# Swapping the first two query chunks' bf16 splits between the Vector engine and GpSimd, with the second key slot's ones fill moved to GpSimd

A Trainium2 kernel in raw Bass, reviewed for correctness before it was run.

## The reference

~~~python
import numpy as np
import jax
import jax.numpy as jnp
def _softmax(x, axis=-1):
    return jax.nn.softmax(x, axis=axis)
def _gelu(x):
    return jax.nn.gelu(x, approximate=True)
def _silu(x):
    return jax.nn.silu(x)
def _sigmoid(x):
    return jax.nn.sigmoid(x)
def _layernorm(x, axis=-1, eps=1e-05):
    m = jnp.mean(x, axis=axis, keepdims=True)
    v = jnp.var(x, axis=axis, keepdims=True)
    return (x - m) / jnp.sqrt(v + eps)
def _scatter_add(tgt, idx, src, axis=0):
    return tgt.at[idx].add(src)
def _segment_sum(src, seg, n):
    return jax.ops.segment_sum(src, seg, n)
kernel_name = 'mk_seq_postln_d1_jaxref_r8_77414c'
def setup_inputs(seed: int=0):
    np.random.seed(seed)
    _w = jnp.asarray
    def _L0_attn_setup():
        import math
        import jax, jax.numpy as jnp
        import numpy as np
        EMBED_DIM = 128
        NUM_HEADS = 16
        HEAD_DIM = EMBED_DIM // NUM_HEADS
        def _xavier(key, fan_in, fan_out):
            lim = math.sqrt(6.0 / (fan_in + fan_out))
            return jax.random.uniform(key, (fan_out, fan_in), jnp.float32, -lim, lim)
        key = jax.random.key(seed)
        kx, kq, kk, kv, ko = jax.random.split(key, 5)
        B, L = (4, 256)
        x = jax.random.normal(kx, (B, L, EMBED_DIM), jnp.float32)
        return {'x': x, 'wq': _xavier(kq, EMBED_DIM, EMBED_DIM), 'bq': jnp.zeros((EMBED_DIM,), jnp.float32), 'wk': _xavier(kk, EMBED_DIM, EMBED_DIM), 'bk': jnp.zeros((EMBED_DIM,), jnp.float32), 'wv': _xavier(kv, EMBED_DIM, EMBED_DIM), 'bv': jnp.zeros((EMBED_DIM,), jnp.float32), 'wo': _xavier(ko, EMBED_DIM, EMBED_DIM), 'bo': jnp.zeros((EMBED_DIM,), jnp.float32)}
    _L0_attn_in = _L0_attn_setup()
    def _L0_ffn_setup():
        import jax, jax.numpy as jnp
        import numpy as np
        D_IN, D_HID = (128, 512)
        def _ternary(key, shape):
            return jax.random.randint(key, shape, -1, 2).astype(jnp.float32)
        def _tlin(x, w, s):
            return jnp.einsum('bsi,oi->bso', x, w) * s
        key = jax.random.key(seed)
        ks = jax.random.split(key, 12)
        inv = lambda fan: 1.0 / np.sqrt(fan).astype(np.float32)
        return {'x': jax.random.normal(ks[0], (4, 256, D_IN), dtype=jnp.float32), 'w1_w': _ternary(ks[1], (D_HID, D_IN)), 'w1_s': jax.random.uniform(ks[2], (D_HID,), dtype=jnp.float32) * inv(D_IN), 'w2_w': _ternary(ks[3], (D_HID, D_IN)), 'w2_s': jax.random.uniform(ks[4], (D_HID,), dtype=jnp.float32) * inv(D_IN), 'h1_w': _ternary(ks[5], (D_HID, D_HID)), 'h1_s': jax.random.uniform(ks[6], (D_HID,), dtype=jnp.float32) * inv(D_HID), 'h2_w': _ternary(ks[7], (D_HID, D_HID)), 'h2_s': jax.random.uniform(ks[8], (D_HID,), dtype=jnp.float32) * inv(D_HID), 'w3_w': _ternary(ks[9], (D_IN, D_HID)), 'w3_s': jax.random.uniform(ks[10], (D_IN,), dtype=jnp.float32) * inv(D_HID)}
    _L0_ffn_in = _L0_ffn_setup()
    _d = {'L0_attn_x': _L0_attn_in['x'], 'L0_attn_wq': _L0_attn_in['wq'], 'L0_attn_bq': _L0_attn_in['bq'], 'L0_attn_wk': _L0_attn_in['wk'], 'L0_attn_bk': _L0_attn_in['bk'], 'L0_attn_wv': _L0_attn_in['wv'], 'L0_attn_bv': _L0_attn_in['bv'], 'L0_attn_wo': _L0_attn_in['wo'], 'L0_attn_bo': _L0_attn_in['bo'], 'L0_ffn_w1_w': _L0_ffn_in['w1_w'], 'L0_ffn_w1_s': _L0_ffn_in['w1_s'], 'L0_ffn_w2_w': _L0_ffn_in['w2_w'], 'L0_ffn_w2_s': _L0_ffn_in['w2_s'], 'L0_ffn_h1_w': _L0_ffn_in['h1_w'], 'L0_ffn_h1_s': _L0_ffn_in['h1_s'], 'L0_ffn_h2_w': _L0_ffn_in['h2_w'], 'L0_ffn_h2_s': _L0_ffn_in['h2_s'], 'L0_ffn_w3_w': _L0_ffn_in['w3_w'], 'L0_ffn_w3_s': _L0_ffn_in['w3_s']}
    _x0 = _d['L0_attn_x']
    _d['L0_attn_x'] = jax.random.normal(jax.random.fold_in(jax.random.key(seed), 1), (2, 1024, 128), dtype=_x0.dtype)
    del _x0
    return _d
def reference(L0_attn_x, L0_attn_wq, L0_attn_bq, L0_attn_wk, L0_attn_bk, L0_attn_wv, L0_attn_bv, L0_attn_wo, L0_attn_bo, L0_ffn_w1_w, L0_ffn_w1_s, L0_ffn_w2_w, L0_ffn_w2_s, L0_ffn_h1_w, L0_ffn_h1_s, L0_ffn_h2_w, L0_ffn_h2_s, L0_ffn_w3_w, L0_ffn_w3_s):
    def _L0_attn_ref(x, wq, bq, wk, bk, wv, bv, wo, bo):
        import math
        import jax, jax.numpy as jnp
        import numpy as np
        EMBED_DIM = 128
        NUM_HEADS = 16
        HEAD_DIM = EMBED_DIM // NUM_HEADS
        def _xavier(key, fan_in, fan_out):
            lim = math.sqrt(6.0 / (fan_in + fan_out))
            return jax.random.uniform(key, (fan_out, fan_in), jnp.float32, -lim, lim)
        B, L, D = x.shape
        H, Dh = (NUM_HEADS, HEAD_DIM)
        def proj(w, b):
            return (jnp.einsum('bld,ed->ble', x, w) + b).reshape(B, L, H, Dh).transpose(0, 2, 1, 3)
        q, k, v = (proj(wq, bq), proj(wk, bk), proj(wv, bv))
        scale = 1.0 / math.sqrt(H)
        scores = jnp.einsum('bhqd,bhkd->bhqk', q, k) * scale
        attn = jax.nn.softmax(scores, axis=-1)
        out = jnp.einsum('bhqk,bhkd->bhqd', attn, v)
        out = out.transpose(0, 2, 1, 3).reshape(B, L, D)
        return jnp.einsum('bld,ed->ble', out, wo) + bo
    def _L0_ffn_ref(x, w1_w, w1_s, w2_w, w2_s, h1_w, h1_s, h2_w, h2_s, w3_w, w3_s):
        import jax, jax.numpy as jnp
        import numpy as np
        D_IN, D_HID = (128, 512)
        def _ternary(key, shape):
            return jax.random.randint(key, shape, -1, 2).astype(jnp.float32)
        def _tlin(x, w, s):
            return jnp.einsum('bsi,oi->bso', x, w) * s
        h = jax.nn.silu(_tlin(x, w1_w, w1_s)) * _tlin(x, w2_w, w2_s)
        h = jax.nn.gelu(_tlin(h, h1_w, h1_s), approximate=False)
        h = jax.nn.gelu(_tlin(h, h2_w, h2_s), approximate=False)
        return _tlin(h, w3_w, w3_s)
    x = L0_attn_x
    x = _layernorm(x + _L0_attn_ref(x, L0_attn_wq, L0_attn_bq, L0_attn_wk, L0_attn_bk, L0_attn_wv, L0_attn_bv, L0_attn_wo, L0_attn_bo), axis=-1)
    x = _layernorm(x + _L0_ffn_ref(x, L0_ffn_w1_w, L0_ffn_w1_s, L0_ffn_w2_w, L0_ffn_w2_s, L0_ffn_h1_w, L0_ffn_h1_s, L0_ffn_h2_w, L0_ffn_h2_s, L0_ffn_w3_w, L0_ffn_w3_s), axis=-1)
    return x
_drawn_inputs = setup_inputs
def setup_inputs(seed=0):
    import zlib
    import numpy as np
    out = dict(_drawn_inputs(seed))
    spreads = {'L0_attn_bq': (0.0, 0.8),
     'L0_attn_bk': (0.0, 0.8),
     'L0_attn_bv': (0.0, 0.1),
     'L0_attn_bo': (0.0, 0.1)}
    factors = {'L0_ffn_w1_w': 8.0,
     'L0_ffn_w1_s': 8.0,
     'L0_ffn_w2_w': 8.0,
     'L0_ffn_w2_s': 8.0,
     'L0_ffn_h1_w': 8.0,
     'L0_ffn_h1_s': 8.0,
     'L0_ffn_h2_w': 8.0,
     'L0_ffn_h2_s': 8.0,
     'L0_ffn_w3_w': 8.0,
     'L0_ffn_w3_s': 8.0}
    for name, (base, spread) in spreads.items():
        noise = np.random.default_rng([zlib.crc32(name.encode()), seed]).standard_normal(out[name].shape)
        drawn = base * np.exp(spread * noise) if base else spread * noise
        out[name] = jnp.asarray(drawn.astype(out[name].dtype))
    for name, factor in factors.items():
        out[name] = (out[name] * factor).astype(out[name].dtype)
    return out
~~~

## The kernel before

This version passed the check below.

Parts that the change does not touch are left out, as marked.

~~~python
from contextlib import ExitStack
import concourse.bass as bass
from concourse import mybir
ALU = mybir.AluOpType
ACT = mybir.ActivationFunctionType
AX = mybir.AxisListType
F32 = mybir.dt.float32
BF16 = mybir.dt.bfloat16
P = 128
B, L, D = 2, 1024, 128
H, DH = 16, 8
HID = 512
TOK = B * L
SCALE = 1.0 / H ** 0.5
EPS = 1e-5
C = 512
NC_ = TOK // C
HG = 4
NG = H // HG
G_ALL = B * NG
QC = L // C
U_ALL = G_ALL * QC
KT = L // P
PARTS = 3
ROWS = DH * PARTS * PARTS
MROWS = ROWS + PARTS
QT = C // P
TURNS = HG * QT
LEAD = 7
TSTEP = 5
PER = 4
STEPS = PER * KT
ITERS = U_ALL // PER
LOAD_INC = [16 * (PARTS + 1), 16 * PARTS]
STORE_INC = 16 * PARTS
MROW_INC = 16
MT = HID // P
TILES = C // P
ST_BANK = [0, 1, 7, 1]
MAX_BANK, PV_BANK, T_BANK = 2, 6, 7
JOB_BANKS = [0, 1, 6, 7]
WO_BANK, X1T_BANK, INEXACT_BANK = [2, 3, 6, 7], [5, 4, 6, 7], 4
GATE_BANK, GELU_BANK, W3_BANK = 0, 4, 0
SLICE = {"w1": 0, "w2": 1, "h1": 2, "h2": 2 + MT, "w3": 2 + 2 * MT}
SLICES = 3 + 2 * MT
WINDOWS = (2, 3, 4, 2)
FLAGGED = 8
ORDER = [("gate", 0), ("gate", 1), ("h1", 0), ("h1", 1), ("gate", 2), ("gate", 3)]
ORDER += [("h1", c) for c in (2, 3)] + [("h2", c) for c in range(NC_)]
RING = 4
MOVES = [(0, 0, 8), (1, 0, 6), (1, 6, 7), (1, 7, 8)]
MOVED = [16 * HG * NG, 16 * HG * (NG - 1), 16 * HG, 16 * HG]
PIECES = [(3, 0, 2), (3, 2, 4)]
DVE_JOBS = [0, 1, 3]
JOBS = [("k", 0), ("k", 1), ("q", 0), ("q", 1), ("k", 2), ("k", 3), ("q", 2), ("q", 3)]
def build(nc, xT, x, wqT, wkT, wvT, woT, bq, bk, bv, bo, w1T, w2T, h1T, h2T, w3T,
          w1s, w2s, h1s, h2s, w3s, k_dram, q_dram, den_dram, out):
    with ExitStack() as ctx:
        def sb(name, shape, dt=F32):
            return ctx.enter_context(nc.sbuf_tensor(name, shape, dt))
        def sem(name):
            return ctx.enter_context(nc.semaphore(name))
        xT_sb = sb("xT_sb", [P, TOK])
        xres = sb("xres", [P, TOK // P, D])
        wq_sb, wk_sb, wv_sb = (sb(f"w{n}_sb", [P, D]) for n in "qkv")
        wo_sb = wq_sb
        w_sb = sb("w_sb", [P, SLICES, HID])
        w_first = sb("w_first", [P, SLICES, HID], BF16)
        w_more = w_sb[:, :, :].rearrange("p n c -> p (n c)").bitcast(BF16)\
            .rearrange("p (n a c) -> p n a c", a=2, c=HID)
        w_left = sb("w_left", [P, HID])
        bq_sb, bk_sb = sb("bq_sb", [P, 1]), sb("bk_sb", [P, 1])
        bv_bc, bo_bc, s3_bc = (sb(n, [P, D]) for n in ("bv_bc", "bo_bc", "s3_bc"))
        s_sb = {n: sb(f"{n}_sb", [P, MT]) for n in ("w1s", "w2s", "h1s", "h2s")}
        ident, ident_bf = sb("ident", [P, P]), sb("ident_bf", [P, P], BF16)
        arena = [sb(f"arena{n}", [P, PARTS * MT * TOK], BF16) for n in range(2)]
        hid = [a[:, :].rearrange("p (i m t) -> p i m t", i=PARTS, m=MT) for a in arena]
        qk = arena[0][:, 0:4 * HG * L]
        qx = qk[:, 0:2 * HG * L].rearrange("p (s c h t) -> p s c h t", s=2, c=QC, h=HG)
        kx = qk[:, 2 * HG * L:4 * HG * L].rearrange("p (s h t) -> p s h t", s=2, h=HG)
        proj = arena[0][:, 4 * HG * L:].bitcast(F32).rearrange("p (n c) -> p n c", c=C)
        attn = arena[1][:, 0:2 * U_ALL * C].bitcast(F32).rearrange("p (u c) -> p u c", c=C)
        probs = arena[1][:, 2 * U_ALL * C:].bitcast(F32).rearrange("p (s h c) -> p s h c", s=2, h=HG)
        prt = sb("prt", [P, 2 * PARTS * TOK], BF16)
        part = {n: prt[:, a * PARTS * TOK:(a + 1) * PARTS * TOK].rearrange("p (i t) -> p i t", i=PARTS)
                for a, n in enumerate("qk")}
        den = prt[:, 0:2 * TOK].bitcast(F32)
        x1T = prt[:, 2 * TOK:5 * TOK].rearrange("p (i t) -> p i t", i=PARTS)
        gate = prt[:, 5 * TOK:6 * TOK].bitcast(F32).rearrange("p (s c) -> p s c", s=2)
        attn_c = xT_sb
        den_c = [sb(f"den_c{n}", [P, 16 * k]) for n, k in enumerate((8, 6, 1, 1))]
        v_sb = sb("v_sb", [P, G_ALL, KT, HG * DH])
        v_pad = sb("v_pad", [P, 2, KT, HG, 32])
        negmax = sb("negmax", [P, 2, TURNS])
        zeros = sb("zeros", [P, TURNS])
        mrest = sb("mrest", [P, TURNS])
        mpart = sb("mpart", [P, 2, P // TURNS, TURNS], BF16)
        mT = sb("mT", [P, 2, P], BF16)
        x1 = v_sb[:, :, :, :].rearrange("p g k e -> p (g k e)").rearrange("p (t d) -> p t d", d=D)
        hf = sb("hf", [P, RING, C])
        nonzero = hf[:, :, :].rearrange("p n c -> p (n c)").bitcast(BF16)\
            .rearrange("p (n c) -> p n c", c=HID)
        ones = sb("ones", [P, 1], BF16)
        inexact = sb("inexact", [1, 1], mybir.dt.int32)
        z = sb("z", [P, 2, TILES, D])
        xr = z[:, :, :, :].rearrange("p s t d -> p s (t d)")
        any_more = sb("any_more", [1, 1])
        warmed = sb("warmed", [P, 1])
        stats, mv = sb("stats", [P, TILES, 6]), sb("mv", [P, 2, TILES, 2])
        veps, rstd, power = sb("veps", [P, 2, TILES]), sb("rstd", [P, 2, TILES]), sb("power", [P, TILES])
        ps = ctx.enter_context(nc.psum_tensor("ps", [P, 8, C], F32))
        ps_t = ps[:, T_BANK, :].bitcast(BF16)[:, 0:P]
        in_x = [sem(f"in_x{c}") for c in range(NC_)]
        in_k, in_q, in_v = sem("in_k"), sem("in_q"), sem("in_v")
        in_bk, in_bq = sem("in_bk"), sem("in_bq")
        in_mid = sem("in_mid")
        in_ffn = sem("in_ffn")
        zeros_set = sem("zeros_set")
        rows_set = sem("rows_set")
        ones_set = sem("ones_set")
        ident_ready = sem("ident_ready")
        job_done = sem("job_done")
        v_proj = sem("v_proj")
        proj_ready = sem("proj_ready")
        split_act = sem("split_act")
        split_dve = sem("split_dve")
        split_q0 = sem("split_q0")
        split_pool = sem("split_pool")
        v_ready = sem("v_ready")
        k_out = [sem(f"k_out{b}") for b in range(B)]
        q_out = [sem(f"q_out{c}") for c in range(NC_)]
        rows_in = [[sem(f"rows_in{s}{c}") for c in range(QC)] for s in range(2)]
        v_staged = sem("v_staged")
        max_scores = sem("max_scores")
        max_taken = sem("max_taken")
        msplit_step = sem("msplit_step")
        max_split = sem("max_split")
        max_turned = sem("max_turned")
        max_copied = sem("max_copied")
        mrow_in = [sem(f"mrow_in{s}") for s in range(2)]
        scores = sem("scores")
        exp_done = sem("exp_done")
        pv_done = sem("pv_done")
        unit_out = sem("unit_out")
        moved = [sem(f"moved{n}") for n in range(len(MOVES))]
        den_in = [sem(f"den_in{n}") for n in range(len(MOVES))]
        den_ready = sem("den_ready")
        den_out = sem("den_out")
        den_back = [sem(f"den_back{n}") for n in range(len(MOVES))]
        xres_ready = sem("xres_ready")
        in_w = sem("in_w")
        w_step = sem("w_step")
        flagged = sem("flagged")
        counted = sem("counted")
        inexact_set = sem("inexact_set")
        chunk_normed = sem("chunk_normed")
        wo_done = sem("wo_done")
        z_step = sem("z_step")
        z_ready = sem("z_ready")
        stats_ready = sem("stats_ready")
        var_ready = sem("var_ready")
        pow_step = sem("pow_step")
        rstd_ready = sem("rstd_ready")
        x1_ready = sem("x1_ready")
        x1_turned = sem("x1_turned")
        x1_split = sem("x1_split")
        x1T_ready = sem("x1T_ready")
        tile_mm = sem("tile_mm")
        tile_act = sem("tile_act")
        gated = sem("gated")
        part1 = sem("part1")
        left1 = sem("left1")
        part2 = sem("part2")
        hid_ready = sem("hid_ready")
        last_step = sem("last_step")
        last_ready = sem("last_ready")
        w3_done = sem("w3_done")
        out_ready = sem("out_ready")
        out_in = sem("out_in")
        block = ctx.enter_context(nc.Block())
        @block.sync
        def _(sp):
            xT_c = xT.rearrange("p (c t) -> c p t", c=NC_)
            sp.dma_start(xT_sb[:, 0:C], xT_c[0]).then_inc(in_x[0], 16)
            sp.dma_start(bk_sb[:], bk).then_inc(in_bk, 16)
            sp.dma_start(xT_sb[:, C:2 * C], xT_c[1]).then_inc(in_x[1], 16)
            sp.dma_start(bq_sb[:], bq).then_inc(in_bq, 16)
            sp.dma_start(wv_sb[:], wvT).then_inc(in_v, 16)
            for c in range(2, NC_):
                sp.dma_start(xT_sb[:, c * C:(c + 1) * C], xT_c[c]).then_inc(in_x[c], 16)
            sp.dma_start(bv_bc[:], bv.partition_broadcast(P)).then_inc(in_v, 16)
            def store_k(b, i):
                sp.dma_start(k_dram[i, :, b * NG:(b + 1) * NG].rearrange("d g h t -> (g h) d t"),
                             part["k"][:, i, b * L:(b + 1) * L]).then_inc(k_out[b], 16)
            def store_q(c, i):
                b, qc = c // QC, c % QC
                sp.dma_start(q_dram[i, :, qc, b * NG:(b + 1) * NG].rearrange("d g h t -> (g h) d t"),
                             part["q"][:, i, c * C:(c + 1) * C]).then_inc(q_out[c], 16)
            def load_k(g, slot):
                src = k_dram[:, :, bass.ds(g, 1)].rearrange("j d o h t -> o (j d) (h t)")
                sp.dma_start(kx[0:ROWS, slot].rearrange("r h t -> r (h t)"),
                             src.broadcast_to([PARTS, PARTS * DH, HG * L])).then_inc(rows_in[slot][0], 16)
            def load_q(g, slot, qc):
                for i in range(PARTS):
                    r = slice(DH * PARTS * i, DH * PARTS * (i + 1))
                    src = q_dram[i, :, qc, bass.ds(g, 1)].rearrange("d o h t -> o d (h t)")
                    sp.dma_start(qx[r, slot, qc].rearrange("r h t -> r (h t)"),
                                 src.broadcast_to([PARTS, DH, HG * C])).then_inc(rows_in[slot][qc], 16)
            def load_rows(g, slot):
                load_k(g, slot)
                load_q(g, slot, 0)
                load_q(g, slot, 1)
            def load_max(i, w):
                slot, qc = w // QC % 2, w % QC
                sp.wait_ge(max_copied, i * PER + w + 1)
                sp.dma_start(qx[ROWS:MROWS, slot, qc, :, :].rearrange("i h t -> i (h t)"),
                             mT[0:PARTS * TURNS, w % 2, :]).then_inc(mrow_in[w % 2], 16)
            sp.wait_ge(rows_set, 1)
            for i in range(PARTS):
                if i == 0:
                    sp.wait_ge(split_act, 2)
                else:
                    sp.wait_ge(split_dve, 4 + i)
                store_k(0, i)
            for i in range(PARTS):
                if i > 0:
                    sp.wait_ge(split_q0, 1 + i)
                else:
                    sp.wait_ge(split_act, 3)
                store_q(0, i)
            sp.wait_ge(k_out[0], STORE_INC)
            load_k(0, 0)
            sp.wait_ge(q_out[0], STORE_INC)
            load_q(0, 0, 0)
            sp.wait_ge(split_dve, 3 * 3)
            for i in range(PARTS):
                store_q(1, i)
            sp.wait_ge(q_out[1], STORE_INC)
            load_q(0, 0, 1)
            sp.wait_ge(rows_set, 2)
            load_rows(1, 1)
            load_max(0, 0)
            sp.wait_ge(split_pool, 2 * 3)
            for i in range(PARTS):
                store_k(1, i)
            for c in range(QC):
                sp.wait_ge(split_pool, (3 + c) * 3)
                for i in range(PARTS):
                    store_q(QC + c, i)
            sp.wait_ge(k_out[1], STORE_INC)
            for c in (2, 3):
                sp.wait_ge(q_out[c], STORE_INC)
            for dst, src in ((w_sb[:, SLICE["w1"], :], w1T), (w_sb[:, SLICE["w2"], :], w2T),
                             (w_sb[:, SLICE["h1"]:SLICE["h1"] + MT, :], h1T.rearrange("(k p) o -> p k o", p=P)),
                             (w_sb[:, SLICE["h2"]:SLICE["h2"] + MT, :], h2T.rearrange("(k p) o -> p k o", p=P)),
                             (w_sb[:, SLICE["w3"], :].rearrange("p (k o) -> p k o", k=MT),
                              w3T.rearrange("(k p) o -> p k o", p=P))):
                sp.dma_start(dst, src).then_inc(in_w, 16)
            with sp.Fori(0, ITERS - 1) as i:
                load_max(i, 1)
                load_max(i, 2)
                sp.wait_ge(scores, i * (STEPS * HG) + STEPS * HG // 2)
                load_rows(i * 2 + 2, 0)
                load_max(i, 3)
                load_max(i, 4)
                sp.wait_ge(scores, i * (STEPS * HG) + STEPS * HG)
                load_rows(i * 2 + 3, 1)
            sp.dma_start(xres[:], x.rearrange("(t p) d -> p t d", p=P)).then_inc(in_mid, 16)
            sp.dma_start(bo_bc[:], bo.partition_broadcast(P)).then_inc(in_mid, 16)
            sp.dma_start(wo_sb[:], woT).then_inc(in_mid, 16)
            for dst, src in ((s3_bc[:], w3s.partition_broadcast(P)),
                             (s_sb["w1s"][:], w1s), (s_sb["w2s"][:], w2s),
                             (s_sb["h1s"][:], h1s), (s_sb["h2s"][:], h2s)):
                sp.dma_start(dst, src).then_inc(in_ffn, 16)
            def gather(n):
                b, u0, u1 = MOVES[n]
                sp.wait_ge(unit_out, b * 8 + u1)
                for j in range(HG):
                    row = attn[32 * j + DH:32 * j + DH + 1, b * 8 + u0:b * 8 + u1, :]
                    sp.dma_start(den_c[n][32 * j:32 * j + 32, :],
                                 row.rearrange("o u c -> o (u c)").rearrange("o (x y) -> o x y", x=32))\
                      .then_inc(den_in[n], 16)
            def spread(n):
                b, u0, u1 = MOVES[n]
                sp.wait_ge(den_ready, n + 1)
# ... lines 286 to 330 left out
        def _(act):
# ... lines 332 to 338 left out
            for n, (name, c) in enumerate(JOBS):
# ... lines 340 to 345 left out
                nc.scalar.activation(part[name][:, 0, c * C:(c + 1) * C], proj[:, n, :],
                                     ACT.Copy).then_inc(split_act, 1)
            def exps(i, k, heads=range(HG)):
                for h in heads:
# ... lines 350 to 397 left out
                for n in range(len(tiles) + 2):
                    if n < len(tiles):
                        if n == arena_from:
                            for k in range(len(MOVES)):
                                act.wait_ge(moved[k], MOVED[k])
                                act.wait_ge(den_in[k], 64)
                        first(*tiles[n])
                    if 0 <= n - 1 < len(tiles):
                        second(*tiles[n - 1])
                    if n >= 2:
                        third(*tiles[n - 2])
                    if n + 1 < len(tiles) and tiles[n + 1][1] != tiles[n][1]:
                        warm(ACT.Silu if tiles[n + 1][1] == "gate" else ACT.Gelu)
            warm(ACT.Silu)
            act.wait_ge(in_ffn, 80)
            steps([(order, name, c, m) for order, (name, c) in enumerate(ORDER[0:6]) for m in range(MT)],
                  ORDER.index(("h1", 0)) * MT)
            warm(ACT.Gelu)
            with act.Fori(2, NC_) as c:
                steps([(c + 4, "h1", c, m) for m in range(MT)])
            with act.Fori(0, NC_ - 1) as c:
                steps([(c + 8, "h2", c, m) for m in range(MT)])
            last = (len(ORDER) - 1, "h2", NC_ - 1)
            for m in range(MT):
                first(*last, m)
                second(*last, m)
                if m > 0:
                    third(*last, m - 1)
        @block.gpsimd
        def _(pool):
            nc.gpsimd.memset(zeros[:], 0.0).then_inc(zeros_set, 1)
            nc.gpsimd.memset(ones[:], 1.0).then_inc(ones_set, 1)
            none = zeros[:, 0:1].broadcast_to([P, C])
            def split(n, steps, done):
                name, c = JOBS[n]
                at = slice(c * C, (c + 1) * C)
                pool.wait_ge(split_act, n + 1)
                nc.gpsimd.tensor_tensor(proj[:, n, :], proj[:, n, :], part[name][:, 0, at],
                                        ALU.subtract).then_inc(steps, 1)
                pool.wait_ge(steps, done + 1)
                nc.gpsimd.tensor_tensor(part[name][:, 1, at], proj[:, n, :], none, ALU.add).then_inc(steps, 1)
                pool.wait_ge(steps, done + 2)
                nc.gpsimd.tensor_tensor(part[name][:, 2, at], proj[:, n, :], part[name][:, 1, at],
                                        ALU.subtract).then_inc(steps, 1)
            nc.gpsimd.memset(ident[:], 1.0).then_inc(ident_ready, 1)
            pool.wait_ge(ident_ready, 1)
            nc.gpsimd.affine_select(out=ident[:], in_=ident[:], compare_op=ALU.is_equal, fill=0.0, base=0,
                                    pattern=[[-1, P]], channel_multiplier=1).then_inc(ident_ready, 1)
            pool.wait_ge(ident_ready, 2)
            nc.gpsimd.tensor_copy(ident_bf[:], ident[:]).then_inc(ident_ready, 1)
            split(2, split_q0, 0)
            nc.gpsimd.memset(power[:], -0.5).then_inc(ones_set, 1)
            nc.gpsimd.memset(v_pad[:], 1.0).then_inc(ones_set, 1)
            nc.gpsimd.memset(mpart[:], 0.0).then_inc(ones_set, 1)
            pool.wait_ge(ones_set, 4)
            def stage_v(g, slot):
                nc.gpsimd.tensor_copy(
                    v_pad[:, slot, :, :, 0:DH],
                    v_sb[:, :, :, :].rearrange("p g k (h d) -> p (g k) h d", h=HG)[:, bass.ds(g * KT, KT), :, :]
                ).then_inc(v_staged, 1)
            def split_max(i, w):
                m, parts = negmax[:, w % 2, :], mpart[:, w % 2, :, :]
                done = i * (3 * PER) + 3 * w
                pool.wait_ge(max_taken, i * (PER * TURNS) + w * TURNS + TURNS)
                nc.gpsimd.tensor_tensor(parts[:, 0, :], m, zeros[:], ALU.add).then_inc(msplit_step, 1)
                pool.wait_ge(msplit_step, done + 1)
                nc.gpsimd.tensor_tensor(mrest[:], m, parts[:, 0, :], ALU.subtract).then_inc(msplit_step, 1)
                pool.wait_ge(msplit_step, done + 2)
                nc.gpsimd.tensor_tensor(parts[:, 1, :], mrest[:], zeros[:], ALU.add)\
                  .then_inc(msplit_step, 1)
                pool.wait_ge(msplit_step, done + 3)
                nc.gpsimd.tensor_tensor(parts[:, 2, :], mrest[:], parts[:, 1, :], ALU.subtract)\
                  .then_inc(max_split, 1)
            split(4, split_pool, 0)
            split(5, split_pool, 3)
            pool.wait_ge(v_ready, 2)
            stage_v(0, 0)
            stage_v(1, 1)
            split_max(0, 0)
            split(6, split_pool, 6)
            split(7, split_pool, 9)
            pool.wait_ge(v_ready, NC_)
            def split_w(n):
                w, first, second, third = w_sb[:, n, :], w_first[:, n, :], w_more[:, n, 0, :], w_more[:, n, 1, :]
                nc.gpsimd.tensor_tensor(first, w, none, ALU.add).then_inc(w_step, 1)
                pool.wait_ge(w_step, n * 4 + 1)
                nc.gpsimd.tensor_tensor(w_left[:], w, first, ALU.subtract).then_inc(w_step, 1)
                pool.wait_ge(w_step, n * 4 + 2)
                nc.gpsimd.tensor_tensor(second, w_left[:], none, ALU.add).then_inc(w_step, 1)
                pool.wait_ge(w_step, n * 4 + 3)
                nc.gpsimd.tensor_tensor(third, w_left[:], second, ALU.subtract).then_inc(w_step, 1)
                pool.wait_ge(w_step, n * 4 + 4)
            with pool.Fori(0, ITERS - 1) as i:
                split_max(i, 1)
                split_max(i, 2)
                pool.wait_ge(pv_done, i * STEPS + STEPS // 2)
                stage_v(i * 2 + 2, 0)
                split_max(i, 3)
                split_max(i, 4)
                pool.wait_ge(pv_done, i * STEPS + STEPS)
                stage_v(i * 2 + 3, 1)
            def rstds(n, slot, k):
                pool.wait_ge(var_ready, n + 1)
                nc.gpsimd.tensor_scalar(veps[:, slot, 0:k], mv[:, slot, 0:k, 1], EPS, None, ALU.add)\
                  .then_inc(pow_step, 1)
                pool.wait_ge(pow_step, n + 1)
                nc.gpsimd.tensor_tensor(rstd[:, slot, 0:k], veps[:, slot, 0:k], power[:, 0:k], ALU.pow)\
                  .then_inc(rstd_ready, 1)
            def third_x1(c):
                pool.wait_ge(x1_split, 3 * c + 3)
                nc.gpsimd.tensor_tensor(x1T[:, 2, c * C:(c + 1) * C], xr[:, c % 2, :],
                                        x1T[:, 1, c * C:(c + 1) * C], ALU.subtract).then_inc(x1T_ready, 1)
            def thirds(order, name, c, tiles=MT):
                dst = hid[name == "h1"]
                for m in range(tiles):
                    pool.wait_ge(part2, order * MT + m + 1)
                    nc.gpsimd.tensor_tensor(dst[:, 2, m, bass.ds(c * C, C)], hf[:, m % RING, :],
                                            dst[:, 1, m, bass.ds(c * C, C)], ALU.subtract)\
                      .then_inc(hid_ready, 1)
            pool.wait_ge(in_w, 80)
            for w in range(PER):
                if w > 0:
                    split_max(ITERS - 1, w)
                if w == 1:
                    pool.wait_ge(in_mid, 48)
                    nc.gpsimd.tensor_tensor(xres[:], xres[:],
                                            bo_bc[:, :].unsqueeze(1).broadcast_to([P, TOK // P, D]),
                                            ALU.add).then_inc(xres_ready, 1)
                for n in range(sum(WINDOWS[0:w]), sum(WINDOWS[0:w + 1])):
                    split_w(n)
            for c in (0, 1):
                rstds(c, c % 2, TILES)
            for c in (0, 1):
                third_x1(c)
            thirds(0, "gate", 0)
            thirds(1, "gate", 1)
            for c in (2, 3):
                rstds(c, c % 2, TILES)
            thirds(2, "h1", 0)
            third_x1(2)
            third_x1(3)
            thirds(3, "h1", 1)
            thirds(4, "gate", 2)
            thirds(5, "gate", 3)
            with pool.Fori(2, NC_) as c:
                thirds(c + 4, "h1", c)
            thirds(8, "h2", 0)
            for c in range(1, NC_):
                thirds(c + 8, "h2", c, MT if c < NC_ - 1 else MT - 1)
                rstds(c + (NC_ - 1), (c - 1) % 2, TILES)
            for n, (c, t0, t1) in enumerate(PIECES):
                rstds(n + 2 * NC_ - 1, 1 - n, t1 - t0)
        @block.vector
        def _(dve):
            nc.vector.memset(kx[64:MROWS, 0, :, :], 1.0).then_inc(rows_set, 1)
            def split(n):
                name, c = JOBS[n]
                at = slice(c * C, (c + 1) * C)
                done = 3 * DVE_JOBS.index(n)
                dve.wait_ge(split_act, n + 1)
                nc.vector.tensor_tensor(proj[:, n, :], proj[:, n, :], part[name][:, 0, at],
                                        ALU.subtract).then_inc(split_dve, 1)
                dve.wait_ge(split_dve, done + 1)
                nc.vector.tensor_copy(part[name][:, 1, at], proj[:, n, :]).then_inc(split_dve, 1)
                dve.wait_ge(split_dve, done + 2)
                nc.vector.tensor_tensor(part[name][:, 2, at], proj[:, n, :], part[name][:, 1, at],
                                        ALU.subtract).then_inc(split_dve, 1)
            for n in DVE_JOBS:
                split(n)
            nc.vector.memset(kx[64:MROWS, 1, :, :], 1.0).then_inc(rows_set, 1)
            dve.wait_ge(in_v, 32)
            for c in range(NC_):
                dve.wait_ge(v_proj, c + 1)
                b, k0 = c // (NC_ // B), (c % (NC_ // B)) * TILES
                nc.vector.tensor_tensor(
                    v_sb[:, b * NG:(b + 1) * NG, k0:k0 + TILES, :],
                    ps[:, MAX_BANK + c, :].rearrange("p (t g e) -> p g t e", t=TILES, g=NG),
                    bv_bc[:, :].rearrange("p (g e) -> p g e", g=NG).unsqueeze(2)
                    .broadcast_to([P, NG, TILES, HG * DH]),
                    ALU.add).then_inc(v_ready, 1)
            def turn(i, t):
                dve.wait_ge(max_scores, i * (PER * TURNS) + t + 1)
                if t % TURNS == 0 and t >= 2 * TURNS:
                    dve.wait_ge(max_split, i * PER + t // TURNS - 1)
                bank = MAX_BANK + 2 * (t % 2)
                nc.vector.tensor_reduce(negmax[:, t // TURNS % 2, t % TURNS:t % TURNS + 1],
                                        ps[:, bank:bank + 2, :], AX.XY, ALU.max, negate=True)\
                  .then_inc(max_taken, 1)
            for t in range(TURNS + LEAD):
                turn(0, t)
            with dve.Fori(0, ITERS - 1) as i:
                for k in range(STEPS):
                    turn(i, TURNS + LEAD + 2 * k)
                    turn(i, TURNS + LEAD + 2 * k + 1)
            def invert(n):
                dve.wait_ge(den_in[n], 64)
                nc.vector.reciprocal(den_c[n][:], den_c[n][:]).then_inc(den_ready, 1)
            def norm(c):
                if c == 0:
                    dve.wait_ge(den_back[0], 16 * NG)
                    dve.wait_ge(moved[0], MOVED[0])
                if c == QC:
                    dve.wait_ge(den_back[1], 16 * (NG - 1))
                    dve.wait_ge(moved[1], MOVED[1])
                if c >= QC:
                    dve.wait_ge(den_back[c], 16)
                    dve.wait_ge(moved[c], MOVED[c])
                at = slice(c * C, (c + 1) * C)
                nc.vector.tensor_tensor(attn_c[:, at], attn_c[:, at], den[:, at], ALU.mult)\
                  .then_inc(chunk_normed, 1)
            def flag(n0, n1):
                dve.wait_ge(w_step, 4 * n1)
                nc.vector.tensor_scalar(nonzero[:, 0:n1 - n0, :], w_more[:, n0:n1, 0, :], 0.0, None,
                                        ALU.not_equal).then_inc(flagged, 1)
            def statistics(n, slot, psum, add, scaled=False):
                tiles = add.shape[1]
                zc = z[:, slot, 0:tiles]
                psum = psum.rearrange("p (t d) -> p t d", t=tiles)
                if scaled:
                    nc.vector.tensor_tensor(zc, psum, s3_bc[:, :].unsqueeze(1).broadcast_to([P, tiles, D]),
                                            ALU.mult).then_inc(z_step, 1)
                    dve.wait_ge(z_step, n - (NC_ - 1))
                nc.vector.tensor_tensor(zc, zc if scaled else psum, add, ALU.add).then_inc(z_ready, 1)
                dve.wait_ge(z_ready, n + 1)
                for t in range(tiles):
                    ins = nc.vector.bn_stats(stats[:, t, :], zc[:, t, :])
                ins.then_inc(stats_ready, 1)
                dve.wait_ge(stats_ready, n + 1)
                for t in range(tiles):
                    ins = nc.vector.bn_aggr(mv[:, slot, t, :], stats[:, t, :])
                ins.then_inc(var_ready, 1)
            def normalize(n, slot, dst):
                dve.wait_ge(rstd_ready, n + 1)
                for t in range(dst.shape[1]):
                    ins = nc.vector.tensor_scalar(dst[:, t, :], z[:, slot, t, :], mv[:, slot, t, 0:1],
                                                  rstd[:, slot, t:t + 1], ALU.subtract, ALU.mult)
                return ins
# ... lines 635 to 645 left out
            def split_x1(c):
                at = slice(c * C, (c + 1) * C)
                bank = ps[:, X1T_BANK[c], :]
                dve.wait_ge(x1_turned, c + 1)
                nc.vector.tensor_copy(x1T[:, 0, at], bank).then_inc(x1_split, 1)
                dve.wait_ge(x1_split, 3 * c + 1)
                nc.vector.tensor_tensor(xr[:, c % 2, :], bank, x1T[:, 0, at], ALU.subtract)\
                  .then_inc(x1_split, 1)
                dve.wait_ge(x1_split, 3 * c + 2)
                nc.vector.tensor_copy(x1T[:, 1, at], xr[:, c % 2, :]).then_inc(x1_split, 1)
            def gate_tile(order, c, m):
                at = order * MT + m
                dve.wait_ge(tile_act, at + 1)
                if order > 0:
                    dve.wait_ge(hid_ready, at - RING + 1)
                nc.vector.scalar_tensor_tensor(
                    out=hf[:, m % RING, :], in0=ps[:, GATE_BANK + 2 * (m % 2) + 1, :],
                    scalar=s_sb["w2s"][:, m:m + 1], in1=gate[:, m % 2, :],
                    op0=ALU.mult, op1=ALU.mult).then_inc(gated, 1)
            def leave(order, name, c, m):
                dve.wait_ge(part1, order * MT + m + 1)
                nc.vector.tensor_tensor(hf[:, m % RING, :], hf[:, m % RING, :],
                                        hid[name == "h1"][:, 0, m, bass.ds(c * C, C)], ALU.subtract)\
                  .then_inc(left1, 1)
# ... lines 670 to 695 left out
            dve.wait_ge(counted, 2)
            nc.vector.tensor_reduce(any_more[:], ps[0:1, INEXACT_BANK, :], AX.X, ALU.max)\
              .then_inc(flagged, 1)
            dve.wait_ge(flagged, 3)
            nc.vector.tensor_scalar(inexact[:], any_more[:], 0.0, None, ALU.is_gt).then_inc(inexact_set, 1)
            first_apply(1)
            split_x1(0)
# ... lines 703 to 734 left out
            dve.wait_ge(left1, len(ORDER) * MT)
            nc.vector.tensor_copy(hid[0][:, 1, MT - 1, at], hf[:, (MT - 1) % RING, :]).then_inc(last_step, 1)
            dve.wait_ge(last_step, 1)
            nc.vector.tensor_tensor(hid[0][:, 2, MT - 1, at], hf[:, (MT - 1) % RING, :],
                                    hid[0][:, 1, MT - 1, at], ALU.subtract).then_inc(last_ready, 1)
            last_stats(2)
# ... lines 741 to 747 left out
        def _(pe):
# ... lines 749 to 767 left out
            def turn(i, t, half):
# ... lines 769 to 775 left out
                ins = nc.tensor.matmul(ps[:, MAX_BANK + 2 * (t % 2) + half, :],
                                       qx[0:ROWS, slot, qc, h, q * P:(q + 1) * P],
                                       kx[0:ROWS, slot, h, half * C:(half + 1) * C], start=True, stop=True)
                if half == 1:
                    ins.then_inc(max_scores, 1)
# ... lines 781 to 786 left out
            def score(i, k, h, last=False):
# ... lines 788 to 793 left out
                if kt == 0 and h == 0:
                    pe.wait_ge(mrow_in[w % 2], i * (PER // 2 * MROW_INC) + (w // 2 + 1) * MROW_INC)
                nc.tensor.matmul(ps[:, ST_BANK[h], :], kx[0:MROWS, slot, h, kt * P:(kt + 1) * P],
                                 qx[0:MROWS, slot, qc, h, :], start=True, stop=True)\
                  .then_inc(scores, 1)
            def product(i, k):
# ... lines 800 to 856 left out
            BEHIND = {STEPS - 9: (out_proj, 0), STEPS - 8: (out_proj, 1),
# ... lines 858 to 957 left out
def kernel(L0_attn_x, L0_attn_wq, L0_attn_bq, L0_attn_wk, L0_attn_bk, L0_attn_wv, L0_attn_bv,
# ... lines 959 to 981 left out
    args = {n: nc.dram_tensor(f"in_{n}", a.shape, F32, kind="ExternalInput").ap() for n, a in arrays.items()}
    k_dram = nc.dram_tensor("parts_k", (PARTS, DH, G_ALL, HG, L), BF16, kind="Internal").ap()
    q_dram = nc.dram_tensor("parts_q", (PARTS, DH, QC, G_ALL, HG, C), BF16, kind="Internal").ap()
    den_dram = nc.dram_tensor("den", (B, HG, NG, L), F32, kind="Internal").ap()
    out = nc.dram_tensor("out", (TOK, D), F32, kind="ExternalOutput").ap()
# ... lines 987 to 990 left out
~~~

## The change

The change shortens the path to the first attention unit. The split of query chunk 0 into three bf16 parts moves to the Vector engine, right behind the two key chunks, so its parts can be stored and loaded earlier. GpSimd takes query chunk 1 and also fills the ones rows of `kx` slot 1, so the Vector engine reaches the value bias adds sooner. The store waits in the sync stream are renumbered to match the new owners.

~~~diff
--- before.py
+++ after.py
@@ -50,9 +50,9 @@
 RING = 4
 MOVES = [(0, 0, 8), (1, 0, 6), (1, 6, 7), (1, 7, 8)]
 MOVED = [16 * HG * NG, 16 * HG * (NG - 1), 16 * HG, 16 * HG]
 PIECES = [(3, 0, 2), (3, 2, 4)]
-DVE_JOBS = [0, 1, 3]
+DVE_JOBS = [0, 1, 2]
 JOBS = [("k", 0), ("k", 1), ("q", 0), ("q", 1), ("k", 2), ("k", 3), ("q", 2), ("q", 3)]
 def build(nc, xT, x, wqT, wkT, wvT, woT, bq, bk, bv, bo, w1T, w2T, h1T, h2T, w3T,
           w1s, w2s, h1s, h2s, w3s, k_dram, q_dram, den_dram, out):
     with ExitStack() as ctx:
@@ -123,9 +123,9 @@
         v_proj = sem("v_proj")
         proj_ready = sem("proj_ready")
         split_act = sem("split_act")
         split_dve = sem("split_dve")
-        split_q0 = sem("split_q0")
+        split_q1 = sem("split_q1")
         split_pool = sem("split_pool")
         v_ready = sem("v_ready")
         k_out = [sem(f"k_out{b}") for b in range(B)]
         q_out = [sem(f"q_out{c}") for c in range(NC_)]
@@ -222,18 +222,18 @@
                 else:
                     sp.wait_ge(split_dve, 4 + i)
                 store_k(0, i)
             for i in range(PARTS):
-                if i > 0:
-                    sp.wait_ge(split_q0, 1 + i)
+                if i == 0:
+                    sp.wait_ge(split_act, 3)
                 else:
-                    sp.wait_ge(split_act, 3)
+                    sp.wait_ge(split_dve, 7 + i)
                 store_q(0, i)
             sp.wait_ge(k_out[0], STORE_INC)
             load_k(0, 0)
             sp.wait_ge(q_out[0], STORE_INC)
             load_q(0, 0, 0)
-            sp.wait_ge(split_dve, 3 * 3)
+            sp.wait_ge(split_q1, 3)
             for i in range(PARTS):
                 store_q(1, i)
             sp.wait_ge(q_out[1], STORE_INC)
             load_q(0, 0, 1)
@@ -444,9 +444,10 @@
             nc.gpsimd.affine_select(out=ident[:], in_=ident[:], compare_op=ALU.is_equal, fill=0.0, base=0,
                                     pattern=[[-1, P]], channel_multiplier=1).then_inc(ident_ready, 1)
             pool.wait_ge(ident_ready, 2)
             nc.gpsimd.tensor_copy(ident_bf[:], ident[:]).then_inc(ident_ready, 1)
-            split(2, split_q0, 0)
+            split(3, split_q1, 0)
+            nc.gpsimd.memset(kx[64:MROWS, 1, :, :], 1.0).then_inc(rows_set, 1)
             nc.gpsimd.memset(power[:], -0.5).then_inc(ones_set, 1)
             nc.gpsimd.memset(v_pad[:], 1.0).then_inc(ones_set, 1)
             nc.gpsimd.memset(mpart[:], 0.0).then_inc(ones_set, 1)
             pool.wait_ge(ones_set, 4)
@@ -563,9 +564,8 @@
                 nc.vector.tensor_tensor(part[name][:, 2, at], proj[:, n, :], part[name][:, 1, at],
                                         ALU.subtract).then_inc(split_dve, 1)
             for n in DVE_JOBS:
                 split(n)
-            nc.vector.memset(kx[64:MROWS, 1, :, :], 1.0).then_inc(rows_set, 1)
             dve.wait_ge(in_v, 32)
             for c in range(NC_):
                 dve.wait_ge(v_proj, c + 1)
                 b, k0 = c // (NC_ // B), (c % (NC_ // B)) * TILES
~~~

## The check

The check is the build for the chip, then a run in the instruction-level simulator with its race detector on. The run must end, and the outputs must be finite and agree with the reference within bounds. The ways it can end:

A. it passes
B. a data race: two accesses to the same memory (SBUF, PSUM or DRAM) that nothing orders, a PSUM bank conflict among them
C. a semaphore race: a wait that different increments can meet, or an increment or clear that is not ordered with a wait and can change what the wait sees
D. deadlock or hang: instructions wait on each other for ever, whether the build finds the cycle, the simulator stops, or the run times out
E. NaN or inf turns up in an output or on the way
F. wrong values: finite, but they differ from the reference by more than the check allows
G. a read of memory that was never written or still holds another tile's data, or an access out of bounds
H. the build refuses the kernel: no space, an operand or instruction that the hardware rules do not allow, or a check of the builder such as low-precision accumulation
I. the chip stops the program with an error

## The review, before the run

**Split counts.** `DVE_JOBS = [0, 1, 2]` gives job 2 `done = 6`, so its steps bring `split_dve` to 7, 8 and 9. Part 1 is written at 8 and part 2 at 9. The stores wait `split_dve, 7 + i`, which is 8 for i=1 and 9 for i=2. Part 0 comes from ScalarE, and `split_act, 3` covers it. This is safe.

**Query chunk 1.** `split(3, split_q1, 0)` waits `split_act, 4`, then steps `split_q1` to 1, 2 and 3. All three stores sit behind `sp.wait_ge(split_q1, 3)`. Part 0 is ordered transitively through the `split_act` wait on Pool. Only Pool increments `split_q1`. This is safe.

**proj and part buffers.** `proj` has 8 slots (8192 bf16 columns viewed as 4096 fp32), one per job, so nothing is reused. Jobs 2 and 3 write disjoint columns of `part["q"]`. `none` comes from `zeros`, which Pool set earlier, as in the old version.

**Memset on Pool.** `kx[64:MROWS, 1, :, :]` is SBUF, starts at partition 64, covers 11 partitions and holds 4096 bf16 per partition. The shape, dtype and start are those the Vector engine used, and PSUM is not involved. No build refusal is expected.

**Slot 1 data order.** `load_rows(1, 1)` overwrites rows 64..71, so the fill must come first. `sp.wait_ge(rows_set, 2)` needs both increments, so it covers Pool's fill. Rows 72..74 keep the ones, and PE reads them only after the later loads. This is safe.

**rows_set.** This place deserves the least trust. Before the change both increments came from the Vector engine, so value 1 could only mean that slot 0 was filled. Now the Vector engine does `memset(kx[64:MROWS, 0, :, :], 1.0).then_inc(rows_set, 1)` and Pool does `memset(kx[64:MROWS, 1, :, :], 1.0).then_inc(rows_set, 1)`. The sync stream still executes `sp.wait_ge(rows_set, 1)` first, and either increment meets it.

Does anything put Pool's increment after the Vector engine's, or after that wait? Before its memset Pool waits on `ident_ready` and `split_q1` (its own) and on `split_act >= 4` (ScalarE). In the code shown, `split_act` is raised by ScalarE copies of `proj` into `part`. Those follow from the projections and have no visible reason to wait on the Vector engine's first memset. The input loads that sync issues for them come before the `rows_set` wait, so they do not order Pool after it. The engines are independent instruction streams that meet only through semaphores (the Trainium skill, "Trainium Architecture — The Big Picture"). The two increments are therefore concurrent, and Pool's is also unordered with the wait for 1.

In time the Vector engine's memset is its first instruction, while Pool's follows four ScalarE splits and a full Pool split. The run would almost surely see the intended increment first, and the values would be right. That is timing rather than order, and a detector that works on ordering should object.

**Does a data race follow?** `load_k(0, 0)` overwrites rows 64..71 of slot 0 after sync has also waited `split_dve` 5 and 6, which the Vector engine raises after its memset. The bytes are probably protected by that path. The defect is therefore the ambiguous semaphore rather than the bytes themselves.

**Other semaphores.** The visible engine-raised ones keep one incrementing engine each: `split_act`, `split_dve`, `split_pool`, `hid_ready`, and a separate `last_ready` for the Vector engine's last tile. `rows_set` is the only visible one the change gives two.

**Deadlock.** Pool's split(3) needs only ScalarE, sync's `rows_set, 2` needs only that and the two memsets, and `v_ready` still follows the Vector engine's three splits. No cycle appears.

**Numerics.** Both engines use the same subtract, round, subtract sequence on fp32, already used for other jobs. No change is expected.

Chances: A 14%, B 5%, C 76%, D 1%, E 0.5%, F 1%, G 1%, H 1%, I 0.5%.

Forecast: C

## The result

The version failed with a data race.

~~~text
RaceCondition: Serialization hazard (Pool instruction with Q7 core 4 writing SBUF partitions 64-79 then Pool instruction with Q7 core 0 writing SBUF partitions 64-79): the earlier instruction is Pool instruction #13 and engine Pool is only synchronized with Pool instructions through #12 when the current instruction issues; two Q7 cores both reading, or both writing, the same 16 SBUF partitions at the same time can corrupt data and hang the Pool engine (seen on trn2 hardware). Make the Pool engine wait for the earlier instruction's completion before it issues the current one.
Earlier instruction:
I-1663 :  PL TensorTensor wait:S[split_q1]>=2 out=[dt.bfloat16@prt_set+4608:[[12288, 128], [1, 512]]] in=[dt.float32@arena0_set+9728:[[12288, 128], [1, 512]], dt.bfloat16@prt_set+2560:[[12288, 128], [1, 512]]] op=AluOpType.subtract  update:S[split_q1]++1
Current instruction:
I-1664 :  PL Memset out=[dt.bfloat16@arena0_set+1585152:[[24576, 11], [1, 4096]]] mode=Const constant=16256  update:S[rows_set]++1
~~~

## The repair

A later version passed the same check. Against the failing version:

~~~diff
--- before.py
+++ after.py
@@ -110,19 +110,19 @@
         veps, rstd, power = sb("veps", [P, 2, TILES]), sb("rstd", [P, 2, TILES]), sb("power", [P, TILES])
         ps = ctx.enter_context(nc.psum_tensor("ps", [P, 8, C], F32))
         ps_t = ps[:, T_BANK, :].bitcast(BF16)[:, 0:P]
         in_x = [sem(f"in_x{c}") for c in range(NC_)]
         in_k, in_q, in_v = sem("in_k"), sem("in_q"), sem("in_v")
         in_bk, in_bq = sem("in_bk"), sem("in_bq")
         in_mid = sem("in_mid")
         in_ffn = sem("in_ffn")
         zeros_set = sem("zeros_set")
-        rows_set = sem("rows_set")
+        rows_set = [sem(f"rows_set{s}") for s in range(2)]
         ones_set = sem("ones_set")
         ident_ready = sem("ident_ready")
         job_done = sem("job_done")
         v_proj = sem("v_proj")
         proj_ready = sem("proj_ready")
         split_act = sem("split_act")
         split_dve = sem("split_dve")
         split_q1 = sem("split_q1")
         split_pool = sem("split_pool")
@@ -209,19 +209,19 @@
             def load_rows(g, slot):
                 load_k(g, slot)
                 load_q(g, slot, 0)
                 load_q(g, slot, 1)
             def load_max(i, w):
                 slot, qc = w // QC % 2, w % QC
                 sp.wait_ge(max_copied, i * PER + w + 1)
                 sp.dma_start(qx[ROWS:MROWS, slot, qc, :, :].rearrange("i h t -> i (h t)"),
                              mT[0:PARTS * TURNS, w % 2, :]).then_inc(mrow_in[w % 2], 16)
-            sp.wait_ge(rows_set, 1)
+            sp.wait_ge(rows_set[0], 1)
             for i in range(PARTS):
                 if i == 0:
                     sp.wait_ge(split_act, 2)
                 else:
                     sp.wait_ge(split_dve, 4 + i)
                 store_k(0, i)
             for i in range(PARTS):
                 if i == 0:
                     sp.wait_ge(split_act, 3)
@@ -231,19 +231,19 @@
             sp.wait_ge(k_out[0], STORE_INC)
             load_k(0, 0)
             sp.wait_ge(q_out[0], STORE_INC)
             load_q(0, 0, 0)
             sp.wait_ge(split_q1, 3)
             for i in range(PARTS):
                 store_q(1, i)
             sp.wait_ge(q_out[1], STORE_INC)
             load_q(0, 0, 1)
-            sp.wait_ge(rows_set, 2)
+            sp.wait_ge(rows_set[1], 1)
             load_rows(1, 1)
             load_max(0, 0)
             sp.wait_ge(split_pool, 2 * 3)
             for i in range(PARTS):
                 store_k(1, i)
             for c in range(QC):
                 sp.wait_ge(split_pool, (3 + c) * 3)
                 for i in range(PARTS):
                     store_q(QC + c, i)
@@ -440,19 +440,21 @@
                 nc.gpsimd.tensor_tensor(part[name][:, 2, at], proj[:, n, :], part[name][:, 1, at],
                                         ALU.subtract).then_inc(steps, 1)
             nc.gpsimd.memset(ident[:], 1.0).then_inc(ident_ready, 1)
             pool.wait_ge(ident_ready, 1)
             nc.gpsimd.affine_select(out=ident[:], in_=ident[:], compare_op=ALU.is_equal, fill=0.0, base=0,
                                     pattern=[[-1, P]], channel_multiplier=1).then_inc(ident_ready, 1)
             pool.wait_ge(ident_ready, 2)
             nc.gpsimd.tensor_copy(ident_bf[:], ident[:]).then_inc(ident_ready, 1)
             split(3, split_q1, 0)
-            nc.gpsimd.memset(kx[64:MROWS, 1, :, :], 1.0).then_inc(rows_set, 1)
+            pool.wait_ge(split_q1, 3)
+            nc.gpsimd.memset(kx[64:MROWS, 1, :, :], 1.0).then_inc(rows_set[1], 1)
+            pool.wait_ge(rows_set[1], 1)
             nc.gpsimd.memset(power[:], -0.5).then_inc(ones_set, 1)
             nc.gpsimd.memset(v_pad[:], 1.0).then_inc(ones_set, 1)
             nc.gpsimd.memset(mpart[:], 0.0).then_inc(ones_set, 1)
             pool.wait_ge(ones_set, 4)
             def stage_v(g, slot):
                 nc.gpsimd.tensor_copy(
                     v_pad[:, slot, :, :, 0:DH],
                     v_sb[:, :, :, :].rearrange("p g k (h d) -> p (g k) h d", h=HG)[:, bass.ds(g * KT, KT), :, :]
                 ).then_inc(v_staged, 1)
@@ -544,19 +546,19 @@
                 thirds(c + 4, "h1", c)
             thirds(8, "h2", 0)
             for c in range(1, NC_):
                 thirds(c + 8, "h2", c, MT if c < NC_ - 1 else MT - 1)
                 rstds(c + (NC_ - 1), (c - 1) % 2, TILES)
             for n, (c, t0, t1) in enumerate(PIECES):
                 rstds(n + 2 * NC_ - 1, 1 - n, t1 - t0)
         @block.vector
         def _(dve):
-            nc.vector.memset(kx[64:MROWS, 0, :, :], 1.0).then_inc(rows_set, 1)
+            nc.vector.memset(kx[64:MROWS, 0, :, :], 1.0).then_inc(rows_set[0], 1)
             def split(n):
                 name, c = JOBS[n]
                 at = slice(c * C, (c + 1) * C)
                 done = 3 * DVE_JOBS.index(n)
                 dve.wait_ge(split_act, n + 1)
                 nc.vector.tensor_tensor(proj[:, n, :], proj[:, n, :], part[name][:, 0, at],
                                         ALU.subtract).then_inc(split_dve, 1)
                 dve.wait_ge(split_dve, done + 1)
                 nc.vector.tensor_copy(part[name][:, 1, at], proj[:, n, :]).then_inc(split_dve, 1)
~~~

## Why

The fault lies between two adjacent Pool lines:

`split(3, split_q1, 0)`
`nc.gpsimd.memset(kx[64:MROWS, 1, :, :], 1.0).then_inc(rows_set, 1)`

The last step of `split` writes `part["q"]`, part 2, chunk 1. Part 2 starts at column 2·2048 and chunk 1 adds 512, which gives the printed offset 4608 on 128 partitions. That step waits for `split_q1` to reach 2 and raises it to 3. Pool itself never waits for 3; only sync does, with `sp.wait_ge(split_q1, 3)`.

The memset follows with no wait. `MROWS` is 72 + 3 = 75, so it covers 11 partitions, 64 to 74. Its printed offset is 1585152 = 64·24576 + 12288, which is partition 64, `kx` slot 1.

The two instructions write different tensors, and the subtract reads `arena0` only past the memset's columns, so no byte is shared. The hazard is about which Q7 core drives the partitions. According to the message, core 4 writes partitions 64-79 in the 128-partition subtract, and core 0 writes them in the memset. This fits cores being counted from the instruction's first partition.

Core 0 finishes its own share of the subtract, partitions 0-15, and may begin the memset while core 4 is still writing 64-79. The message states that Pool is synchronized only through #12 when the memset issues, and the subtract is #13.

The version before shows that a missing wait alone is not the fault. There, the last step of `split(2, split_q0, 0)` was followed directly by `memset(power[:], -0.5)`, then by the memsets of `v_pad` and `mpart`, with no wait between them, and it passed. All of those start at partition 0 and cover all 128 partitions, so each core follows only itself. The moved memset is the only Pool instruction in the gpsimd block that starts anywhere else.

Two lines of the repair remove the hazard. `pool.wait_ge(split_q1, 3)` makes Pool wait for the subtract's completion before the memset issues, which is what the message asks for. `pool.wait_ge(rows_set[1], 1)` after the memset closes the mirror case, where `memset(power[:], -0.5)` would put core 4 on partitions 64-79 while core 0 may still be filling them. No run shows that second hazard reported on its own, because the run stopped at the first. Both waits are real ordering and do not merely silence the check.

Splitting `rows_set` into two semaphores has no part in the reported hazard. It does make the second wait exact: on the shared semaphore a Pool wait for 1 could be met by the Vector engine's increment. The changed sync waits and the Vector engine's `then_inc(rows_set[0], 1)` follow from that split. The split also removes the ambiguity of `sp.wait_ge(rows_set, 1)`. Whether the detector would have objected to the shared semaphore, had the run gone on, is not settled.

A smaller repair would add the two Pool waits and keep one `rows_set`, with Pool waiting for 2. This was not run, and it would leave the wait for 1 ambiguous.

## On a chip

Possibly: the tool message says that two Q7 cores writing the same 16 partitions at once can corrupt data and hang the Pool engine, and that this was seen on trn2 hardware. The Trainium skill's "GPSIMD Engine Reference" supports the overlap, since consecutive Pool instructions do not hold the cores back from one another. Nothing shown measures this particular pair on a chip.

## The review in hindsight

The review gave B 5% and missed the fault while looking at the right instruction. The step that stopped short is "The shape, dtype and start are those the Vector engine used, and PSUM is not involved. No build refusal is expected." It is true as far as it goes, but it judged the start partition only by build rules. The review never asked which Q7 cores serve partitions 64-74 in the memset and in the Pool instruction just before it.

The code showed both halves. `split` ends by raising `steps` to 3 with no wait behind it, and every other instruction in the gpsimd block starts at partition 0. The skill's GPSIMD page warns that consecutive Pool instructions are no barrier between cores. Its statement of which core owns which partitions can, however, be read as a fixed map, under which this pair looks safe, so the exact core numbers were hard to foresee.

The review listed Pool's waits before the memset as "`ident_ready` and `split_q1` (its own)" without noting that the last is for 2, not 3.

The `rows_set` concern is a sound reading of the code, and the repair does split that semaphore. It is not what the run reported.

## What to carry to other kernels

When an instruction moves to GpSimd, compare the start partitions of its operands with those of the Pool instructions before and after it that no wait separates from it. A helper that waits between its own steps may still leave its last step open: check that the same engine waits for the final count, not only some other engine.
